# A change to a kernel

A Trainium2 kernel in raw Bass. Each change is traced through the code before it is run; then its result is given, and at the end why.

## The inputs

The reference program's inputs, by name, type and shape:

~~~text
x: float32 [128, 128, 512]
adj: float32 [128, 128]
L0_gnn_Wq: float32 [512, 512]
L0_gnn_bq: float32 [512]
L0_gnn_Wk: float32 [512, 512]
L0_gnn_bk: float32 [512]
L0_gnn_Wv: float32 [512, 512]
L0_gnn_bv: float32 [512]
L0_gnn_Wo: float32 [512, 512]
L0_gnn_bo: float32 [512]
L1_gnn_Wq: float32 [512, 512]
L1_gnn_bq: float32 [512]
L1_gnn_Wk: float32 [512, 512]
L1_gnn_bk: float32 [512]
L1_gnn_Wv: float32 [512, 512]
L1_gnn_bv: float32 [512]
~~~

## The kernel

This version passes the check below. Parts that the changes do not touch are left out, as marked.

~~~python
from contextlib import ExitStack
import concourse.bass as bass
from concourse import mybir
F32 = mybir.dt.float32
F32R = mybir.dt.float32r
ALU = mybir.AluOpType
ACT = mybir.ActivationFunctionType
P = 128
NODES = 128
D = 512
H = 8
HD = D // H
NC = D // P
QB = 4
T = QB * NODES
SCALE = 1.0 / 8.0
EPS = 1e-5
SQ = 32
BLK = P // SQ
MASKED = -1000000000.0
BIG = 3.0e38
FIRST = ["k0", "q0", "v0", "o0"]
SECOND = ["k1", "q1", "v1"]
assert HD * 2 == P and NC * 2 == H and QB * NODES == 512
def adj_resnorm_kernel(nc, x_tok, x_feat, adj, wts, biases, out):
    G = x_feat.shape[0]
    with ExitStack() as ctx:
        def sb(name, shape, dt=F32):
            return ctx.enter_context(nc.sbuf_tensor(name, shape, dt))
        def sem(name):
            return ctx.enter_context(nc.semaphore(name))
        x1_tok = nc.dram_tensor("x1_tok", (G, QB, NODES, D), F32, kind="Internal").ap()
        x1_feat = nc.dram_tensor("x1_feat", (G, QB, P, BLK, NC * SQ), F32, kind="Internal").ap()
        w_next = {n: nc.dram_tensor(f"w_next_{n}", (D, D), F32, kind="Internal").ap() for n in SECOND}
# ... lines 35 to 46 left out
        prob_t = [sb(f"prob_t{b}", [P, BLK, 2 * NC * SQ]) for b in range(QB)]
        at_hi = [sb(f"at_hi{b}", [P, NC, NODES], F32R) for b in range(QB)]
        at_lo = [sb(f"at_lo{b}", [P, NC, NODES], F32R) for b in range(QB)]
        x_res = [sb(f"x_res{b}", [P, D]) for b in range(QB)]
# ... lines 51 to 53 left out
        mask = [sb(f"mask{l}", [P, NODES]) for l in range(2)]
# ... lines 55 to 60 left out
        row_sum = [sb(f"row_sum{b}", [P, 2, NC]) for b in range(QB)]
        inv_sum = [sb(f"inv_sum{b}", [P, 2, NC]) for b in range(QB)]
        norm = sb("norm", [P, QB, 10])
        stats = [norm[:, b, 0:6] for b in range(QB)]
        mean_var = [norm[:, b, 6:8] for b in range(QB)]
        var_eps = [norm[:, b, 8:9] for b in range(QB)]
        rstd = [norm[:, b, 9:10] for b in range(QB)]
        minus_half = sb("minus_half", [P, 1])
        idle = xt_lo[1][:, 0, :]
        first_raw = x_raw + x1_bias
        landing = [t[:].rearrange("p a b c -> p (a b c)") for t in prob] + \
                  [t[:].rearrange("p a b -> p (a b)") for t in prob_t]
        ring = [ctx.enter_context(nc.psum_tensor(f"ring{i}", [P, 512], F32)) for i in range(8)]
        K_BANK = [7, 4, 5, 6]
        V_BANK = [7, 4, 5, 6]
# ... lines 76 to 96 left out
        x_lo_first = sem("x_lo_first")
        x_lo_set = sem("x_lo_set")
        x_in = [sem(f"x_in{b}") for b in range(QB)]
        x_res_set = sem("x_res_set")
        k_done = sem("k_done")
        q_done = sem("q_done")
        v_done = sem("v_done")
        k_set = sem("k_set")
        q_set = sem("q_set")
        v_set = sem("v_set")
        score_done = sem("score_done")
        masked_set = sem("masked_set")
# ... lines 109 to 111 left out
        turned_set = sem("turned_set")
        prob_t_in = [sem(f"prob_t_in{b}") for b in range(QB)]
        att_done = sem("att_done")
        at_hi_set = sem("at_hi_set")
        at_lo_set = sem("at_lo_set")
        wo_done = sem("wo_done")
        at1_blocks_set = sem("at1_blocks_set")
        at1_in = [sem(f"at1_in{b}") for b in range(QB)]
        sum_set = sem("sum_set")
        sum_pool = sem("sum_pool")
        stats_set = sem("stats_set")
        mean_set = sem("mean_set")
        eps_set = sem("eps_set")
        rstd_set = sem("rstd_set")
        ln_set = sem("ln_set")
# ... lines 127 to 129 left out
        x1_tok_out = [sem(f"x1_tok_out{i}") for i in range(2)]
        y_out = [sem(f"y_out{b}") for b in range(QB)]
        X_BEFORE = -2
        LAST = 2 * G - 1
        N0 = QB * G
        def need(eng, semaphore, value):
            if not isinstance(value, int) or value > 0:
                eng.wait_ge(semaphore, value)
        def half(t, h):
            return t[:, 2 * h:2 * h + 2, :].rearrange("p c n -> p (c n)")
        def columns(t, u):
            return t[:, :, P * u:P * (u + 1)]
# ... lines 142 to 147 left out
        def layer_of(quad):
            return quad // G if 0 <= quad < 2 * G else None
        def v_of(quad, b):
            return v_first[quad % 2] if b == 0 else v_other[b - 1]
        END_VALUES = {(LAST - 1, 1): 7, (LAST - 1, 2): 0, (LAST - 1, 3): 1,
                      (LAST, 0): 6, (LAST, 1): 7, (LAST, 2): 1, (LAST, 3): 6}
        END_ATTENTION = {(LAST - 1, 0): 2, (LAST - 1, 1): 3, (LAST - 1, 2): 4, (LAST - 1, 3): 5,
                         (LAST, 0): 0, (LAST, 1): 2, (LAST, 2): 3, (LAST, 3): 4}
        def key_bank(s, m):
            return 4 + m if s == LAST else K_BANK[m]
        def value_bank(s, b):
            return b if s == 0 and b > 0 else END_VALUES.get((s, b), V_BANK[b])
        def att_bank(a, b):
            return END_ATTENTION.get((a, b), b)
        def score_bank(b, e):
            return ring[2 * b + e][:].rearrange("p (c n) -> p c n", c=NC)
        def by_head(t):
            return t.rearrange("p n (e c q) -> p e c n q", e=2, c=NC)
        def raw_of(quad, b):
            return x1[b - 2] if quad >= G + 3 and b >= 2 else x_raw[b % 2]
        def blocks1(a, b):
            return (x_raw + x1)[b] if a == LAST else (x1_bias + x1_turned)[b]
        def res_of(a, b):
            return k_all[:, b, :] if a == LAST else x_res[b][:]
        def turned_of(a, b):
            if a == LAST and b >= 2:
                return prob[b - 2][:].rearrange("p a c n -> p (a c n)").rearrange("p (n k) -> p n k", n=BLK)
            return turned[b % 2][:]
        def attention_turned(a, b):
            rows = q_all[:, b, :] if a == LAST else at_lo[b][:].rearrange("p c n -> p (c n)").bitcast(F32)
            return rows.rearrange("p (r c f) -> p r c f", r=BLK, c=NC)
        def carry_attention(eng, a, b):
            if a == LAST:
                eng.wait_ge(score_done, 2 * QB * (LAST + 1))
            else:
                eng.wait_ge(sum_set, QB * a + b - 3)
            eng.wait_ge(at1_blocks_set, QB * (a - G) + b + 1)
            for n in range(BLK):
                eng.dma_start(attention_turned(a, b)[:, n].rearrange("p c f -> p (c f)"),
                              blocks1(a, b)[n * SQ:(n + 1) * SQ].rearrange("p (n k) -> p n k", n=BLK)
                              ).then_inc(at1_in[b], 16)
        def store_y(eng, a, b):
            eng.wait_ge(ln_set, QB * a + b + 1)
            eng.dma_start(out[a - G, b], blocks1(a, b)[:]).then_inc(y_out[b], 16)
        block = ctx.enter_context(nc.Block())
        @block.sync
        def _(sp):
# ... lines 195 to 220 left out
            def load_res(a, b):
                if a == LAST:
                    sp.wait_ge(score_done, 2 * QB * (LAST + 1))
                else:
                    need(sp, ln_set, QB * a + b - 3)
                if a < G:
                    src = x_tok[a, b]
                else:
                    src = x1_tok[a - G, b]
                    sp.wait_ge(x1_tok_out[b % 2], 16 * (2 * (a - G) + b // 2 + 1))
                sp.dma_start(res_of(a, b), src).then_inc(x_in[b], 16)
            def turn_probs(a, b):
                need(sp, att_done, QB * a + b - 3)
                sp.wait_ge(turned_set, 2 * (QB * a + b) + 2)
                for n in range(BLK):
                    sp.dma_start(prob_t[b][:, n], turned_of(a, b)[n * SQ:(n + 1) * SQ]).then_inc(prob_t_in[b], 16)
# ... lines 237 to 249 left out
                    store_y(sp, f, b)
                if f + 1 < LAST:
                    load_res(f + 1, b)
            def step(s):
                a, f = s - 1, s - 2
                la, lf, nxt = layer_of(a), layer_of(f), layer_of(s + 1)
                early = 4 if s + 1 >= G + 3 else 2
                if nxt is not None:
                    for b in range(early):
                        load_raw(s + 1, b, nxt)
                if la is not None:
                    turn_probs(a, 2)
                if lf is not None:
                    finished(f, 0)
                    finished(f, 1)
                if la is not None:
                    turn_probs(a, 3)
                if nxt is not None:
                    for b in range(early, QB):
                        load_raw(s + 1, b, nxt)
                if lf is not None:
                    finished(f, 2)
                    finished(f, 3)
                if s == G - 1:
                    sp.wait_ge(w_next_out, 16 * 3)
                    sp.wait_ge(k_done, NC * G)
                    for h in range(2):
                        load_next("k1", h)
                if s == G - 1:
                    sp.wait_ge(q_done, NC * G)
                    for h in range(2):
                        load_next("q1", h)
                if s == 0:
                    for n in SECOND:
                        sp.dma_start(w_next[n], wts[n]).then_inc(w_next_out, 16)
                if s == LAST:
                    for b in range(QB):
                        load_res(LAST, b)
                    turn_probs(LAST, 0)
                    carry_attention(sp, a, 0)
                    turn_probs(LAST, 1)
                    turn_probs(LAST, 2)
                    turn_probs(LAST, 3)
                    carry_attention(sp, LAST, 0)
                    carry_attention(sp, LAST, 1)
                    store_y(sp, a, 1)
                    carry_attention(sp, LAST, 3)
                    store_y(sp, a, 3)
                    store_y(sp, LAST, 0)
                    store_y(sp, LAST, 2)
                    return
                if la == 1:
                    carry_attention(sp, a, 0)
                    carry_attention(sp, a, 1)
                turn_probs(s, 0)
                if la == 1:
                    carry_attention(sp, a, 2)
                    carry_attention(sp, a, 3)
                turn_probs(s, 1)
                if s == G - 1:
                    sp.wait_ge(v_done, QB * G)
                    for h in range(2):
                        load_next("v1", h)
# ... lines 313 to 328 left out
                             ).then_inc(rows_in, 16)
            for b in range(QB):
                load_res(0, b)
            for s in range(2 * G):
                step(s)
            for b in range(QB):
                sp.wait_ge(y_out[b], 16 * G)
        @block.tensor
        def _(pe):
            def feature_unit(bank, slot, par, m, done, tok=slice(0, T)):
                cols = slice(m * P, m * P + P)
                for c in range(NC):
# ... lines 341 to 355 left out
            def queries(s, m):
                feature_unit(m, "q", s % 2, m, q_done)
            def values(s, b):
                tok = slice(b * NODES, (b + 1) * NODES)
                token_unit(value_bank(s, b), lambda c: xt_hi[s % 2][:, c, tok], lambda c: xt_lo[s % 2][:, c, tok], "v", v_done)
            def project_out(a, b):
                pe.wait_ge(at_hi_set, QB * a + b + 1)
                pe.wait_ge(at_lo_set, QB * a + b + 1)
                token_unit(b, lambda c: at_hi[b][:, c, :], lambda c: at_lo[b][:, c, :], "o", wo_done)
            def scores(s, b):
                tok = slice(b * NODES, (b + 1) * NODES)
                for c in range(NC):
                    for e in range(2):
                        rows = slice(e * HD, (e + 1) * HD)
                        last = pe.matmul(score_bank(b, e)[:, c, :], q_all[rows, c, tok], k_all[rows, c, tok],
                                         start=True, stop=True)
                        if c == NC - 1:
                            last.then_inc(score_done, 1)
            def attend(a, b):
                pe.wait_ge(prob_t_in[b], 64 * (a + 1))
                pe.wait_ge(v_set, QB * a + b + 1)
                for c in range(NC):
                    for e in range(2):
                        h = 2 * c + e
                        last = pe.matmul(ring[att_bank(a, b)][e * HD:(e + 1) * HD, c * NODES:(c + 1) * NODES],
                                         v_of(a, b)[:, h * HD:(h + 1) * HD], by_head(prob_t[b][:])[:, e, c],
                                         start=True, stop=True)
                last.then_inc(att_done, 1)
# ... lines 384 to 449 left out
                if la == 0:
                    for b in range(QB):
                        project_out(a, b)
            def last_step():
                a = LAST - 1
                masked = 2 * QB * LAST
                pe.wait_ge(x_hi_set, X_BEFORE + QB * LAST + QB)
                pe.wait_ge(x_lo_set, X_BEFORE + QB * LAST + QB)
                for m in range(NC):
                    pe.wait_ge(masked_set, masked - 4 + m + 1)
                    keys(LAST, m)
                for m in range(NC):
                    pe.wait_ge(at1_blocks_set, QB * (a - 1 - G) + m + 1)
                    queries(LAST, m)
                pe.wait_ge(k_set, NC * LAST + NC)
                values(a, 1)
                pe.wait_ge(q_set, NC * LAST + NC)
                scores(LAST, 0)
                scores(LAST, 1)
                scores(LAST, 2)
                pe.wait_ge(v_set, QB * a + 2)
                scores(LAST, 3)
                pe.wait_ge(masked_set, masked + 1)
                values(a, 2)
                pe.wait_ge(masked_set, masked + 2)
                values(a, 3)
                for b in range(QB):
                    pe.wait_ge(masked_set, masked + 3 + b)
                    attend(a, b)
                pe.wait_ge(masked_set, masked + 7)
                values(LAST, 0)
                pe.wait_ge(masked_set, masked + 8)
                values(LAST, 1)
                pe.wait_ge(v_set, QB * a + 3)
                attend(LAST, 0)
                pe.wait_ge(v_set, QB * a + 4)
                values(LAST, 2)
                pe.wait_ge(at1_blocks_set, QB * (a - G) + 1)
                attend(LAST, 1)
                pe.wait_ge(v_set, QB * LAST + 1)
                values(LAST, 3)
                pe.wait_ge(at1_blocks_set, QB * (a - G) + 2)
                attend(LAST, 2)
                pe.wait_ge(at1_blocks_set, QB * (a - G) + 3)
                attend(LAST, 3)
            pe.wait_ge(idle_set, 1)
            for n in range(12):
                last = pe.matmul(ring[0][:], idle[:, 0:P], idle, start=True, stop=True)
# ... lines 498 to 502 left out
        def _(act):
# ... lines 504 to 524 left out
            def queries_out(s, m):
                act.wait_ge(q_done, NC * s + m + 1)
                need(act, score_done, 2 * QB * s)
                act.activation(q_all[:, m, :], ring[m][:], ACT.Identity, bias=bq_col[layer_of(s)][:, m:m + 1]
                               ).then_inc(q_set, 1)
            def values_out(s, b):
                act.wait_ge(v_done, QB * s + b + 1)
                need(act, att_done, QB * (s - 1) + b + 1 if b > 0 else QB * (s - 2) + 1)
                act.activation(v_of(s, b)[:], ring[value_bank(s, b)][:], ACT.Copy).then_inc(v_set, 1)
            def exps(a, b):
                for i in range(2):
                    act.wait_ge(masked_set, 2 * (QB * a + b) + i + 1)
                    for n in range(NC):
                        last = act.activation(prob[b][:, i, n, :], prob[b][:, i, n, :], ACT.Exp,
                                              bias=neg_max[b][:, i, n:n + 1], scale=-1.0,
                                              accum_out=row_sum[b][:, i, n:n + 1])
                    last.then_inc(exp_set, 1)
# ... lines 542 to 546 left out
            def step(s):
                a = s - 1
                lp, la = layer_of(s), layer_of(a)
                if lp is not None:
                    for m in range(NC):
                        keys_out(s, m)
                        if s == 0 and m == 1:
                            first_high(4)
                            first_high(5)
                    for m in range(NC):
                        queries_out(s, m)
                        if s == 0 and m < 2:
                            first_high(6 + m)
                    if s == 0:
                        act.wait_ge(small_in, 16 * 5)
                    values_out(s, 0)
                    exps(s, 0)
                    exps(s, 1)
                for b in range(QB):
                    if la == 0:
                        attention_high(a, b)
                exps(s, 2)
                if s < LAST - 1:
                    values_out(s, 1)
                    values_out(s, 2)
                exps(s, 3)
                if s < LAST - 1:
                    values_out(s, 3)
                if s == G - 1:
                    for i in range(6):
                        second_high(i)
# ... lines 578 to 588 left out
            def last_step():
                a = LAST - 1
                for m in range(NC):
                    keys_out(LAST, m)
                for m in range(NC):
                    queries_out(LAST, m)
                values_out(a, 1)
                exps(LAST, 0)
                exps(LAST, 1)
                values_out(a, 2)
                values_out(a, 3)
                exps(LAST, 2)
                exps(LAST, 3)
                values_out(LAST, 0)
                carry_attention(act, a, 1)
                values_out(LAST, 1)
                carry_attention(act, a, 2)
                values_out(LAST, 2)
                carry_attention(act, a, 3)
                values_out(LAST, 3)
                store_y(act, a, 0)
                carry_attention(act, LAST, 2)
                store_y(act, a, 2)
                store_y(act, LAST, 1)
                store_y(act, LAST, 3)
            for s in range(LAST):
                step(s)
            last_step()
        @block.vector
        def _(dve):
# ... lines 619 to 657 left out
            def mask_scores(s, b, layer):
                need(dve, turned_set, 2 * (QB * s + b) - 6)
                for i in range(2):
                    dve.wait_ge(score_done, 2 * (QB * s + b) + i + 1)
                    for n in range(NC):
                        last = dve.tensor_tensor_reduce(prob[b][:, i, n, :], score_bank(b, i)[:, n, :],
                                                        mask[layer][:], -SCALE, BIG, ALU.add, ALU.min,
                                                        neg_max[b][:, i, n:n + 1])
                    last.then_inc(masked_set, 1)
            def invert_sums(a, b):
                for i in range(2):
                    dve.wait_ge(exp_set, 2 * (QB * a + b) + i + 1)
                    dve.reciprocal(inv_sum[b][:, i, :], row_sum[b][:, i, :]).then_inc(inv_set, 1)
            def turn_blocks(a, b):
                if a == LAST and b >= 2:
                    dve.wait_ge(turned_set, 2 * (QB * a + b) - 2)
                elif b >= 2:
                    dve.wait_ge(prob_t_in[b - 2], 64 * (a + 1))
                else:
                    need(dve, prob_t_in[b + 2], 64 * a)
                for i in range(2):
                    dve.wait_ge(norm_set, 2 * (QB * a + b) + i + 1)
                    dve.transpose(by_head(turned_of(a, b))[:, i],
                                  prob[b][:, i].rearrange("p h (n k) -> p h n k", k=SQ)).then_inc(turned_set, 1)
            def attention_low(a, b):
                dve.wait_ge(at_hi_set, QB * a + b + 1)
                dve.tensor_tensor(at_lo[b][:].rearrange("p c n -> p (c n)"), ring[b][:],
                                  at_hi[b][:].rearrange("p c n -> p (c n)").bitcast(F32), ALU.subtract
                                  ).then_inc(at_lo_set, 1)
# ... lines 687 to 690 left out
            def turn_attention(a, b):
                dve.wait_ge(att_done, QB * a + b + 1)
                if a == LAST:
                    dve.wait_ge(x_lo_set, X_BEFORE + QB * (a + 1))
                elif a > G:
                    dve.wait_ge(y_out[b], 16 * (a - G))
                elif b < 2:
                    dve.wait_ge(x1_tok_out[b], 16 * 2 * G)
                else:
                    dve.wait_ge(x1_feat_out[b - 2], 64 * 2 * G)
                dve.transpose(blocks1(a, b)[:].rearrange("p (n c f) -> p c n f", n=BLK, c=NC),
                              ring[att_bank(a, b)][:].rearrange("p (c q n) -> p c n q", c=NC, n=BLK)).then_inc(at1_blocks_set, 1)
            def residual1(a, b):
                dve.wait_ge(at1_in[b], 64 * (a - G + 1))
                dve.wait_ge(x_in[b], 16 * (a + 1))
                total = res_of(a, b).rearrange("p (c r f) -> p r c f", c=NC, r=BLK)
                dve.tensor_tensor(total, attention_turned(a, b), total, ALU.add).then_inc(sum_set, 1)
            def statistics(a, b, summed, value):
                done = QB * a + b + 1
                dve.wait_ge(summed, value)
                dve.bn_stats(stats[b], res_of(a, b)).then_inc(stats_set, 1)
                dve.wait_ge(stats_set, done)
                dve.bn_aggr(mean_var[b], stats[b]).then_inc(mean_set, 1)
                dve.wait_ge(mean_set, done)
                dve.tensor_scalar(var_eps[b], mean_var[b][:, 1:2], EPS, None, ALU.add).then_inc(eps_set, 1)
            def normalise(a, b):
                done = QB * a + b + 1
                dve.wait_ge(rstd_set, done)
                if a < G:
                    need(dve, x1_turned_set, done - 2)
                    need(dve, x1_bias_set, done - 2)
                    rows = x1[b % 2]
                else:
                    dve.wait_ge(at1_in[b], 64 * (a - G + 1))
                    rows = blocks1(a, b)
                dve.tensor_scalar(rows[:], res_of(a, b), mean_var[b][:, 0:1], rstd[b],
                                  ALU.subtract, ALU.mult).then_inc(ln_set, 1)
            def turn_x1(a, b):
                dve.wait_ge(ln_set, QB * a + b + 1)
                need(dve, x1_feat_out[b % 2], 64 * (2 * a + b // 2))
                dve.transpose(x1_turned[b % 2][:], x1[b % 2][:]).then_inc(x1_turned_set, 1)
            def finish_start(f, b):
                if layer_of(f) == 0:
                    residual0(f, b)
                else:
                    residual1(f, b)
                statistics(f, b, sum_set, QB * f + b + 1)
            def finish_end(f, b):
                normalise(f, b)
                if layer_of(f) == 0:
                    turn_x1(f, b)
            def end_of_program():
                a = LAST - 1
                for b in range(3):
                    mask_scores(LAST, b, 1)
                invert_sums(LAST, 0)
                mask_scores(LAST, 3, 1)
                invert_sums(LAST, 1)
                turn_blocks(LAST, 0)
                turn_attention(a, 0)
                turn_blocks(LAST, 1)
                turn_attention(a, 1)
                invert_sums(LAST, 2)
                turn_attention(a, 2)
                turn_attention(a, 3)
                turn_blocks(LAST, 2)
                invert_sums(LAST, 3)
                finish_start(a, 0)
                turn_blocks(LAST, 3)
                turn_attention(LAST, 0)
                finish_end(a, 0)
                statistics(a, 1, sum_pool, 1)
                turn_attention(LAST, 1)
                finish_end(a, 1)
                statistics(a, 2, sum_pool, 2)
                finish_end(a, 2)
                turn_attention(LAST, 2)
                turn_attention(LAST, 3)
                statistics(a, 3, sum_pool, 3)
                statistics(LAST, 0, sum_pool, 4)
                finish_end(a, 3)
                statistics(LAST, 1, sum_pool, 5)
                finish_end(LAST, 0)
                residual1(LAST, 2)
                statistics(LAST, 2, sum_set, QB * a + 2)
                finish_end(LAST, 1)
                residual1(LAST, 3)
                statistics(LAST, 3, sum_set, QB * a + 3)
                finish_end(LAST, 2)
                finish_end(LAST, 3)
            def step(s):
                a, f = s - 1, s - 2
                lp, la, lf = layer_of(s), layer_of(a), layer_of(f)
                if lf is not None:
                    finish_start(f, 0)
                    finish_start(f, 1)
                if la is not None:
                    invert_sums(a, 3)
                    turn_blocks(a, 2)
                if lf is not None:
                    finish_end(f, 0)
                    finish_end(f, 1)
                    finish_start(f, 2)
                    finish_start(f, 3)
                if la is not None:
                    turn_blocks(a, 3)
                if lf is not None:
                    finish_end(f, 2)
                    finish_end(f, 3)
                if s == 0:
                    first_low(6)
                    first_low(7)
                if s + 1 <= LAST:
                    for b in range(QB if s > 0 else 2):
                        x_high(s + 1, b, raw_of(s + 1, b))
                if s == LAST:
                    end_of_program()
                    return
                if lp is not None:
                    mask_scores(s, 0, lp)
                    mask_scores(s, 1, lp)
                    mask_scores(s, 2, lp)
                    invert_sums(s, 0)
                    mask_scores(s, 3, lp)
                    if s == 0:
                        x_high(1, 2, raw_of(1, 2))
                        x_high(1, 3, raw_of(1, 3))
                    invert_sums(s, 1)
                for b in range(QB):
                    if la == 0:
                        attention_low(a, b)
                    elif la == 1:
                        turn_attention(a, b)
                    if lp is not None and b == 1:
                        turn_blocks(s, 0)
                if lp is not None:
                    turn_blocks(s, 1)
                    invert_sums(s, 2)
                if s == 0:
                    add_bias_product()
                if s == G - 1:
                    for i in range(6):
                        second_low(i)
# ... lines 834 to 850 left out
        def _(pool):
# ... lines 852 to 855 left out
            def add_out_bias(a, b):
                pool.wait_ge(x_in[b], 16 * (a + 1))
                pool.tensor_tensor(x_res[b][:], x_res[b][:], bo_row[:], ALU.add).then_inc(x_res_set, 1)
            def normalise_probs(s, b):
                for i in range(2):
                    pool.wait_ge(inv_set, 2 * (QB * s + b) + i + 1)
                    pool.tensor_tensor(prob[b][:, i], prob[b][:, i],
                                       inv_sum[b][:, i, :].unsqueeze(2).to_broadcast([P, NC, NODES]), ALU.mult
                                       ).then_inc(norm_set, 1)
            def residual1(a, b):
                pool.wait_ge(at1_in[b], 64 * (a - G + 1))
                pool.wait_ge(x_in[b], 16 * (a + 1))
                total = res_of(a, b).rearrange("p (c r f) -> p r c f", c=NC, r=BLK)
                pool.tensor_tensor(total, attention_turned(a, b), total, ALU.add).then_inc(sum_pool, 1)
            def inverse_deviation(a, b):
                pool.wait_ge(eps_set, QB * a + b + 1)
                need(pool, ln_set, QB * a + b - 3)
                pool.tensor_tensor(rstd[b], var_eps[b], minus_half[:], ALU.pow).then_inc(rstd_set, 1)
            def add_value_bias(a, b):
                pool.wait_ge(ln_set, QB * a + b + 1)
                need(pool, x1_tok_out[b % 2], 16 * (2 * a + b // 2))
                pool.tensor_tensor(x1_bias[b % 2][:], x1[b % 2][:], bv1_row[:], ALU.add).then_inc(x1_bias_set, 1)
            def step(s):
                a, f = s - 1, s - 2
                lp, la, lf = layer_of(s), layer_of(a), layer_of(f)
                if lf is not None:
                    inverse_deviation(f, 0)
                    inverse_deviation(f, 1)
                if la is not None:
                    normalise_probs(a, 3)
                if lf == 0:
                    add_value_bias(f, 0)
                    add_value_bias(f, 1)
                if lf is not None:
                    inverse_deviation(f, 2)
                    inverse_deviation(f, 3)
                if lf == 0:
                    add_value_bias(f, 2)
                    add_value_bias(f, 3)
                if s == 0:
                    pool.wait_ge(idle_done, 1)
                if s + 1 <= LAST:
                    for b in range(QB):
                        x_low(s + 1, b, raw_of(s + 1, b))
                if s == 0:
                    pool.wait_ge(rows_in, 16 * 2)
                if s == 1:
                    pool.wait_ge(bo_set, 1)
                if la == 0:
                    for b in range(QB):
                        add_out_bias(a, b)
                if lp is not None:
                    normalise_probs(s, 0)
                    normalise_probs(s, 1)
                    normalise_probs(s, 2)
# ... lines 911 to 914 left out
            for s in range(2 * G):
                step(s)
            a = LAST - 1
            normalise_probs(LAST, 3)
            inverse_deviation(a, 0)
            residual1(a, 1)
            residual1(a, 2)
            inverse_deviation(a, 1)
            residual1(a, 3)
            inverse_deviation(a, 2)
            residual1(LAST, 0)
            inverse_deviation(a, 3)
            residual1(LAST, 1)
            for b in range(QB):
                inverse_deviation(LAST, b)
def kernel(**inputs):
    import numpy as np
    import concourse.bacc as bacc
# ... lines 933 to 954 left out
    aps = {n: nc.dram_tensor(n, a.shape, mybir.dt.from_np(a.dtype), kind="ExternalInput").ap()
           for n, a in arrays.items()}
    out = nc.dram_tensor("out", (quads, QB, NODES, D), F32, kind="ExternalOutput").ap()
# ... lines 958 to 962 left out
~~~

## The check

Each version is built for the chip and then run in the instruction-level simulator with its race detector on. The run must end, and the outputs must be finite and agree with the reference within bounds. A version can fail by a data race, a semaphore race, a deadlock, NaN or inf, wrong values, a read of memory that it has not written, or a refusal by the build. The simulator fills memory that was never written with NaN and refuses most reads of bytes that still belong to an earlier tile.

## Change 1, to the kernel above

~~~diff
--- before.py
+++ after.py
@@ -61,10 +61,7 @@
         row_sum = [sb(f"row_sum{b}", [P, 2, NC]) for b in range(QB)]
         inv_sum = [sb(f"inv_sum{b}", [P, 2, NC]) for b in range(QB)]
         norm = sb("norm", [P, QB, 10])
-        stats = [norm[:, b, 0:6] for b in range(QB)]
-        mean_var = [norm[:, b, 6:8] for b in range(QB)]
-        var_eps = [norm[:, b, 8:9] for b in range(QB)]
-        rstd = [norm[:, b, 9:10] for b in range(QB)]
+        norm_last = mask[0][:, 0:QB * 10].rearrange("p (b n) -> p b n", b=QB)
         minus_half = sb("minus_half", [P, 1])
         idle = xt_lo[1][:, 0, :]
         first_raw = x_raw + x1_bias
@@ -97,6 +94,7 @@
         x_lo_first = sem("x_lo_first")
         x_lo_set = sem("x_lo_set")
         x_in = [sem(f"x_in{b}") for b in range(QB)]
+        x_last_in = [sem(f"x_last_in{b}") for b in range(QB)]
         x_res_set = sem("x_res_set")
         k_done = sem("k_done")
         q_done = sem("q_done")
@@ -117,6 +115,7 @@
         wo_done = sem("wo_done")
         at1_blocks_set = sem("at1_blocks_set")
         at1_in = [sem(f"at1_in{b}") for b in range(QB)]
+        at1_last_in = [sem(f"at1_last_in{b}") for b in range(QB)]
         sum_set = sem("sum_set")
         sum_pool = sem("sum_pool")
         stats_set = sem("stats_set")
@@ -135,6 +134,16 @@
         def need(eng, semaphore, value):
             if not isinstance(value, int) or value > 0:
                 eng.wait_ge(semaphore, value)
+        def norm_of(a, b):
+            return norm_last[:, b, :] if a == LAST else norm[:, b, :]
+        def stats(a, b):
+            return norm_of(a, b)[:, 0:6]
+        def mean_var(a, b):
+            return norm_of(a, b)[:, 6:8]
+        def var_eps(a, b):
+            return norm_of(a, b)[:, 8:9]
+        def rstd(a, b):
+            return norm_of(a, b)[:, 9:10]
         def half(t, h):
             return t[:, 2 * h:2 * h + 2, :].rearrange("p c n -> p (c n)")
         def columns(t, u):
@@ -149,10 +158,13 @@
             return quad // G if 0 <= quad < 2 * G else None
         def v_of(quad, b):
             return v_first[quad % 2] if b == 0 else v_other[b - 1]
-        END_VALUES = {(LAST - 1, 1): 7, (LAST - 1, 2): 0, (LAST - 1, 3): 1,
-                      (LAST, 0): 6, (LAST, 1): 7, (LAST, 2): 1, (LAST, 3): 6}
-        END_ATTENTION = {(LAST - 1, 0): 2, (LAST - 1, 1): 3, (LAST - 1, 2): 4, (LAST - 1, 3): 5,
-                         (LAST, 0): 0, (LAST, 1): 2, (LAST, 2): 3, (LAST, 3): 4}
+        END_VALUES = {(LAST - 1, 1): 4, (LAST - 1, 2): 7, (LAST - 1, 3): 0,
+                      (LAST, 0): 3, (LAST, 1): 4, (LAST, 2): 5, (LAST, 3): 7}
+        END_ATTENTION = {(LAST - 1, 0): 5, (LAST - 1, 1): 6, (LAST - 1, 2): 1, (LAST - 1, 3): 2,
+                         (LAST, 0): 6, (LAST, 1): 0, (LAST, 2): 1, (LAST, 3): 2}
+        END_ROWS = [3, 0, 2, 1]
+        def number(a, b):
+            return QB * a + (END_ROWS.index(b) if a == LAST else b) + 1
         def key_bank(s, m):
             return 4 + m if s == LAST else K_BANK[m]
         def value_bank(s, b):
@@ -161,6 +173,8 @@
             return END_ATTENTION.get((a, b), b)
         def score_bank(b, e):
             return ring[2 * b + e][:].rearrange("p (c n) -> p c n", c=NC)
+        def by_query(t):
+            return t.rearrange("p n (q e c) -> p e c n q", e=2, c=NC)
         def by_head(t):
             return t.rearrange("p n (e c q) -> p e c n q", e=2, c=NC)
         def raw_of(quad, b):
@@ -185,9 +199,28 @@
             for n in range(BLK):
                 eng.dma_start(attention_turned(a, b)[:, n].rearrange("p c f -> p (c f)"),
                               blocks1(a, b)[n * SQ:(n + 1) * SQ].rearrange("p (n k) -> p n k", n=BLK)
-                              ).then_inc(at1_in[b], 16)
+                              ).then_inc(at1_last_in[b] if a == LAST else at1_in[b], 16)
+        def wait_residual(eng, a, b):
+            if a == LAST:
+                eng.wait_ge(x_last_in[b], 16)
+            else:
+                eng.wait_ge(x_in[b], 16 * (a + 1))
+        def load_rows(eng, a, b):
+            eng.wait_ge(ln_set, QB * a + b - 3)
+            eng.wait_ge(x1_tok_out[b % 2], 16 * (2 * (a - G) + b // 2 + 1))
+            eng.dma_start(x_res[b][:], x1_tok[a - G, b]).then_inc(x_in[b], 16)
+        def carry_probs(eng, a, b, blocks):
+            eng.wait_ge(att_done, QB * a + b - 3)
+            eng.wait_ge(turned_set, 2 * (QB * a + b) + 2)
+            for n in blocks:
+                eng.dma_start(prob_t[b][:, n], turned_of(a, b)[n * SQ:(n + 1) * SQ]).then_inc(prob_t_in[b], 16)
+        def wait_carried(eng, a, b):
+            if a == LAST:
+                eng.wait_ge(at1_last_in[b], 64)
+            else:
+                eng.wait_ge(at1_in[b], 64 * (a - G + 1))
         def store_y(eng, a, b):
-            eng.wait_ge(ln_set, QB * a + b + 1)
+            eng.wait_ge(ln_set, number(a, b))
             eng.dma_start(out[a - G, b], blocks1(a, b)[:]).then_inc(y_out[b], 16)
         block = ctx.enter_context(nc.Block())
         @block.sync
@@ -228,7 +261,7 @@
                 else:
                     src = x1_tok[a - G, b]
                     sp.wait_ge(x1_tok_out[b % 2], 16 * (2 * (a - G) + b // 2 + 1))
-                sp.dma_start(res_of(a, b), src).then_inc(x_in[b], 16)
+                sp.dma_start(res_of(a, b), src).then_inc(x_last_in[b] if a == LAST else x_in[b], 16)
             def turn_probs(a, b):
                 need(sp, att_done, QB * a + b - 3)
                 sp.wait_ge(turned_set, 2 * (QB * a + b) + 2)
@@ -250,6 +283,27 @@
                     store_y(sp, f, b)
                 if f + 1 < LAST:
                     load_res(f + 1, b)
+            def last_step():
+                a = LAST - 1
+                turn_probs(a, 2)
+                carry_attention(sp, a, 0)
+                carry_attention(sp, a, 1)
+                turn_probs(a, 3)
+                for b in range(QB):
+                    load_res(LAST, b)
+                store_y(sp, a, 0)
+                carry_attention(sp, a, 2)
+                carry_probs(sp, LAST, 0, range(BLK))
+                carry_probs(sp, LAST, 1, range(BLK))
+                carry_probs(sp, LAST, 2, range(BLK))
+                carry_probs(sp, LAST, 3, (2, 3))
+                carry_attention(sp, a, 3)
+                carry_attention(sp, LAST, 0)
+                carry_attention(sp, LAST, 1)
+                store_y(sp, a, 1)
+                store_y(sp, a, 3)
+                store_y(sp, LAST, 0)
+                store_y(sp, LAST, 1)
             def step(s):
                 a, f = s - 1, s - 2
                 la, lf, nxt = layer_of(a), layer_of(f), layer_of(s + 1)
@@ -282,22 +336,6 @@
                 if s == 0:
                     for n in SECOND:
                         sp.dma_start(w_next[n], wts[n]).then_inc(w_next_out, 16)
-                if s == LAST:
-                    for b in range(QB):
-                        load_res(LAST, b)
-                    turn_probs(LAST, 0)
-                    carry_attention(sp, a, 0)
-                    turn_probs(LAST, 1)
-                    turn_probs(LAST, 2)
-                    turn_probs(LAST, 3)
-                    carry_attention(sp, LAST, 0)
-                    carry_attention(sp, LAST, 1)
-                    store_y(sp, a, 1)
-                    carry_attention(sp, LAST, 3)
-                    store_y(sp, a, 3)
-                    store_y(sp, LAST, 0)
-                    store_y(sp, LAST, 2)
-                    return
                 if la == 1:
                     carry_attention(sp, a, 0)
                     carry_attention(sp, a, 1)
@@ -329,8 +367,9 @@
                              ).then_inc(rows_in, 16)
             for b in range(QB):
                 load_res(0, b)
-            for s in range(2 * G):
+            for s in range(LAST):
                 step(s)
+            last_step()
             for b in range(QB):
                 sp.wait_ge(y_out[b], 16 * G)
         @block.tensor
@@ -450,6 +489,14 @@
                 if la == 0:
                     for b in range(QB):
                         project_out(a, b)
+            def attend_tokens(a, b):
+                pe.wait_ge(prob_t_in[b], 64 * (a + 1))
+                pe.wait_ge(v_set, QB * a + b + 1)
+                for h in range(H):
+                    last = pe.matmul(ring[att_bank(a, b)][:, h * HD:(h + 1) * HD],
+                                     by_query(prob_t[b][:]).rearrange("p e c n q -> p e c (n q)")[:, h % 2, h // 2],
+                                     v_of(a, b)[:, h * HD:(h + 1) * HD], start=True, stop=True)
+                last.then_inc(att_done, 1)
             def last_step():
                 a = LAST - 1
                 masked = 2 * QB * LAST
@@ -461,37 +508,44 @@
                 for m in range(NC):
                     pe.wait_ge(at1_blocks_set, QB * (a - 1 - G) + m + 1)
                     queries(LAST, m)
+                    if m == 1:
+                        pe.wait_ge(k_set, NC * LAST + 1)
+                        values(a, 1)
+                        pe.wait_ge(k_set, NC * LAST + 3)
+                        attend(a, 0)
+                        attend(a, 1)
                 pe.wait_ge(k_set, NC * LAST + NC)
-                values(a, 1)
+                values(a, 2)
                 pe.wait_ge(q_set, NC * LAST + NC)
                 scores(LAST, 0)
                 scores(LAST, 1)
+                pe.wait_ge(at1_blocks_set, QB * (a - G) + 1)
                 scores(LAST, 2)
-                pe.wait_ge(v_set, QB * a + 2)
+                pe.wait_ge(at1_blocks_set, QB * (a - G) + 2)
+                pe.wait_ge(v_set, QB * a + 3)
                 scores(LAST, 3)
                 pe.wait_ge(masked_set, masked + 1)
-                values(a, 2)
+                values(a, 3)
                 pe.wait_ge(masked_set, masked + 2)
-                values(a, 3)
-                for b in range(QB):
-                    pe.wait_ge(masked_set, masked + 3 + b)
-                    attend(a, b)
+                attend(a, 2)
+                pe.wait_ge(masked_set, masked + 3)
+                attend(a, 3)
+                pe.wait_ge(masked_set, masked + 4)
+                values(LAST, 0)
+                pe.wait_ge(masked_set, masked + 5)
+                values(LAST, 1)
+                pe.wait_ge(masked_set, masked + 6)
+                values(LAST, 2)
                 pe.wait_ge(masked_set, masked + 7)
-                values(LAST, 0)
+                attend(LAST, 0)
                 pe.wait_ge(masked_set, masked + 8)
-                values(LAST, 1)
-                pe.wait_ge(v_set, QB * a + 3)
-                attend(LAST, 0)
+                values(LAST, 3)
                 pe.wait_ge(v_set, QB * a + 4)
-                values(LAST, 2)
-                pe.wait_ge(at1_blocks_set, QB * (a - G) + 1)
                 attend(LAST, 1)
-                pe.wait_ge(v_set, QB * LAST + 1)
-                values(LAST, 3)
-                pe.wait_ge(at1_blocks_set, QB * (a - G) + 2)
+                pe.wait_ge(at1_blocks_set, QB * (a - G) + 3)
                 attend(LAST, 2)
-                pe.wait_ge(at1_blocks_set, QB * (a - G) + 3)
-                attend(LAST, 3)
+                pe.wait_ge(at1_blocks_set, QB * (a - G) + 4)
+                attend_tokens(LAST, 3)
             pe.wait_ge(idle_set, 1)
             for n in range(12):
                 last = pe.matmul(ring[0][:], idle[:, 0:P], idle, start=True, stop=True)
@@ -531,8 +585,8 @@
                 act.wait_ge(v_done, QB * s + b + 1)
                 need(act, att_done, QB * (s - 1) + b + 1 if b > 0 else QB * (s - 2) + 1)
                 act.activation(v_of(s, b)[:], ring[value_bank(s, b)][:], ACT.Copy).then_inc(v_set, 1)
-            def exps(a, b):
-                for i in range(2):
+            def exps(a, b, halves=(0, 1)):
+                for i in halves:
                     act.wait_ge(masked_set, 2 * (QB * a + b) + i + 1)
                     for n in range(NC):
                         last = act.activation(prob[b][:, i, n, :], prob[b][:, i, n, :], ACT.Exp,
@@ -590,27 +644,33 @@
                 a = LAST - 1
                 for m in range(NC):
                     keys_out(LAST, m)
-                for m in range(NC):
-                    queries_out(LAST, m)
+                queries_out(LAST, 0)
+                store_y(act, a - 1, 0)
+                store_y(act, a - 1, 1)
+                queries_out(LAST, 1)
                 values_out(a, 1)
+                store_y(act, a - 1, 2)
+                store_y(act, a - 1, 3)
+                for b in range(QB):
+                    load_rows(act, a, b)
+                queries_out(LAST, 2)
+                queries_out(LAST, 3)
+                values_out(a, 2)
                 exps(LAST, 0)
-                exps(LAST, 1)
-                values_out(a, 2)
+                exps(LAST, 1, (0,))
                 values_out(a, 3)
+                exps(LAST, 1, (1,))
                 exps(LAST, 2)
                 exps(LAST, 3)
                 values_out(LAST, 0)
-                carry_attention(act, a, 1)
                 values_out(LAST, 1)
-                carry_attention(act, a, 2)
                 values_out(LAST, 2)
-                carry_attention(act, a, 3)
+                carry_probs(act, LAST, 3, (0, 1))
                 values_out(LAST, 3)
-                store_y(act, a, 0)
+                store_y(act, a, 2)
                 carry_attention(act, LAST, 2)
-                store_y(act, a, 2)
-                store_y(act, LAST, 1)
                 store_y(act, LAST, 3)
+                store_y(act, LAST, 2)
             for s in range(LAST):
                 step(s)
             last_step()
@@ -677,7 +737,7 @@
                     need(dve, prob_t_in[b + 2], 64 * a)
                 for i in range(2):
                     dve.wait_ge(norm_set, 2 * (QB * a + b) + i + 1)
-                    dve.transpose(by_head(turned_of(a, b))[:, i],
+                    dve.transpose((by_query if (a, b) == (LAST, 3) else by_head)(turned_of(a, b))[:, i],
                                   prob[b][:, i].rearrange("p h (n k) -> p h n k", k=SQ)).then_inc(turned_set, 1)
             def attention_low(a, b):
                 dve.wait_ge(at_hi_set, QB * a + b + 1)
@@ -701,29 +761,36 @@
                 dve.transpose(blocks1(a, b)[:].rearrange("p (n c f) -> p c n f", n=BLK, c=NC),
                               ring[att_bank(a, b)][:].rearrange("p (c q n) -> p c n q", c=NC, n=BLK)).then_inc(at1_blocks_set, 1)
             def residual1(a, b):
-                dve.wait_ge(at1_in[b], 64 * (a - G + 1))
-                dve.wait_ge(x_in[b], 16 * (a + 1))
+                wait_carried(dve, a, b)
+                wait_residual(dve, a, b)
                 total = res_of(a, b).rearrange("p (c r f) -> p r c f", c=NC, r=BLK)
                 dve.tensor_tensor(total, attention_turned(a, b), total, ALU.add).then_inc(sum_set, 1)
+            def add_attention(a, b):
+                dve.wait_ge(att_done, QB * a + b + 1)
+                wait_residual(dve, a, b)
+                dve.tensor_tensor(res_of(a, b), ring[att_bank(a, b)][:], res_of(a, b), ALU.add).then_inc(sum_set, 1)
             def statistics(a, b, summed, value):
-                done = QB * a + b + 1
+                done = number(a, b)
                 dve.wait_ge(summed, value)
-                dve.bn_stats(stats[b], res_of(a, b)).then_inc(stats_set, 1)
+                dve.bn_stats(stats(a, b), res_of(a, b)).then_inc(stats_set, 1)
                 dve.wait_ge(stats_set, done)
-                dve.bn_aggr(mean_var[b], stats[b]).then_inc(mean_set, 1)
+                dve.bn_aggr(mean_var(a, b), stats(a, b)).then_inc(mean_set, 1)
                 dve.wait_ge(mean_set, done)
-                dve.tensor_scalar(var_eps[b], mean_var[b][:, 1:2], EPS, None, ALU.add).then_inc(eps_set, 1)
+                dve.tensor_scalar(var_eps(a, b), mean_var(a, b)[:, 1:2], EPS, None, ALU.add).then_inc(eps_set, 1)
             def normalise(a, b):
-                done = QB * a + b + 1
+                done = number(a, b)
                 dve.wait_ge(rstd_set, done)
                 if a < G:
                     need(dve, x1_turned_set, done - 2)
                     need(dve, x1_bias_set, done - 2)
                     rows = x1[b % 2]
                 else:
-                    dve.wait_ge(at1_in[b], 64 * (a - G + 1))
+                    if (a, b) == (LAST, 3):
+                        dve.wait_ge(x_lo_set, X_BEFORE + QB * (a + 1))
+                    else:
+                        wait_carried(dve, a, b)
                     rows = blocks1(a, b)
-                dve.tensor_scalar(rows[:], res_of(a, b), mean_var[b][:, 0:1], rstd[b],
+                dve.tensor_scalar(rows[:], res_of(a, b), mean_var(a, b)[:, 0:1], rstd(a, b),
                                   ALU.subtract, ALU.mult).then_inc(ln_set, 1)
             def turn_x1(a, b):
                 dve.wait_ge(ln_set, QB * a + b + 1)
@@ -741,43 +808,42 @@
                     turn_x1(f, b)
             def end_of_program():
                 a = LAST - 1
+                turn_attention(a, 0)
+                turn_attention(a, 1)
+                finish_start(a, 0)
+                finish_start(a, 1)
+                finish_end(a, 0)
                 for b in range(3):
                     mask_scores(LAST, b, 1)
                 invert_sums(LAST, 0)
                 mask_scores(LAST, 3, 1)
+                turn_attention(a, 2)
                 invert_sums(LAST, 1)
                 turn_blocks(LAST, 0)
-                turn_attention(a, 0)
+                turn_attention(a, 3)
+                finish_end(a, 1)
+                invert_sums(LAST, 2)
                 turn_blocks(LAST, 1)
-                turn_attention(a, 1)
-                invert_sums(LAST, 2)
-                turn_attention(a, 2)
-                turn_attention(a, 3)
+                residual1(a, 2)
                 turn_blocks(LAST, 2)
                 invert_sums(LAST, 3)
-                finish_start(a, 0)
+                statistics(a, 2, sum_set, QB * a + 3)
                 turn_blocks(LAST, 3)
                 turn_attention(LAST, 0)
-                finish_end(a, 0)
-                statistics(a, 1, sum_pool, 1)
+                finish_end(a, 2)
                 turn_attention(LAST, 1)
-                finish_end(a, 1)
-                statistics(a, 2, sum_pool, 2)
-                finish_end(a, 2)
                 turn_attention(LAST, 2)
-                turn_attention(LAST, 3)
-                statistics(a, 3, sum_pool, 3)
-                statistics(LAST, 0, sum_pool, 4)
+                finish_start(a, 3)
                 finish_end(a, 3)
-                statistics(LAST, 1, sum_pool, 5)
+                add_attention(LAST, 3)
+                statistics(LAST, 3, sum_set, QB * a + 5)
+                statistics(LAST, 0, sum_pool, 1)
+                finish_end(LAST, 3)
+                statistics(LAST, 2, sum_pool, 2)
                 finish_end(LAST, 0)
-                residual1(LAST, 2)
-                statistics(LAST, 2, sum_set, QB * a + 2)
+                statistics(LAST, 1, sum_pool, 3)
+                finish_end(LAST, 2)
                 finish_end(LAST, 1)
-                residual1(LAST, 3)
-                statistics(LAST, 3, sum_set, QB * a + 3)
-                finish_end(LAST, 2)
-                finish_end(LAST, 3)
             def step(s):
                 a, f = s - 1, s - 2
                 lp, la, lf = layer_of(s), layer_of(a), layer_of(f)
@@ -863,14 +929,15 @@
                                        inv_sum[b][:, i, :].unsqueeze(2).to_broadcast([P, NC, NODES]), ALU.mult
                                        ).then_inc(norm_set, 1)
             def residual1(a, b):
-                pool.wait_ge(at1_in[b], 64 * (a - G + 1))
-                pool.wait_ge(x_in[b], 16 * (a + 1))
+                wait_carried(pool, a, b)
+                wait_residual(pool, a, b)
                 total = res_of(a, b).rearrange("p (c r f) -> p r c f", c=NC, r=BLK)
                 pool.tensor_tensor(total, attention_turned(a, b), total, ALU.add).then_inc(sum_pool, 1)
             def inverse_deviation(a, b):
-                pool.wait_ge(eps_set, QB * a + b + 1)
-                need(pool, ln_set, QB * a + b - 3)
-                pool.tensor_tensor(rstd[b], var_eps[b], minus_half[:], ALU.pow).then_inc(rstd_set, 1)
+                pool.wait_ge(eps_set, number(a, b))
+                if a < LAST:
+                    need(pool, ln_set, QB * a + b - 3)
+                pool.tensor_tensor(rstd(a, b), var_eps(a, b), minus_half[:], ALU.pow).then_inc(rstd_set, 1)
             def add_value_bias(a, b):
                 pool.wait_ge(ln_set, QB * a + b + 1)
                 need(pool, x1_tok_out[b % 2], 16 * (2 * a + b // 2))
@@ -904,7 +971,7 @@
                 if la == 0:
                     for b in range(QB):
                         add_out_bias(a, b)
-                if lp is not None:
+                if s < LAST:
                     normalise_probs(s, 0)
                     normalise_probs(s, 1)
                     normalise_probs(s, 2)
@@ -915,18 +982,19 @@
             for s in range(2 * G):
                 step(s)
             a = LAST - 1
-            normalise_probs(LAST, 3)
             inverse_deviation(a, 0)
-            residual1(a, 1)
-            residual1(a, 2)
             inverse_deviation(a, 1)
-            residual1(a, 3)
+            for b in range(QB):
+                normalise_probs(LAST, b)
             inverse_deviation(a, 2)
+            inverse_deviation(a, 3)
             residual1(LAST, 0)
-            inverse_deviation(a, 3)
+            residual1(LAST, 2)
+            inverse_deviation(LAST, 3)
+            inverse_deviation(LAST, 0)
             residual1(LAST, 1)
-            for b in range(QB):
-                inverse_deviation(LAST, b)
+            inverse_deviation(LAST, 2)
+            inverse_deviation(LAST, 1)
 def kernel(**inputs):
     import numpy as np
     import concourse.bacc as bacc
~~~

### Trace

1. The hunks, in order.
 - `norm_last` is 40 columns of `mask[0]`; `stats`, `mean_var`, `var_eps` and `rstd` become functions of (a, b).
 - New semaphores `x_last_in[b]` and `at1_last_in[b]`.
 - New bank tables `END_VALUES` and `END_ATTENTION`; `END_ROWS = [3, 0, 2, 1]` with `number`; the view `by_query`.
 - New helpers `wait_residual`, `load_rows`, `carry_probs`, `wait_carried`.
 - SP gets its own `last_step`; ACT takes the a-1 stores, the `x_res` loads and half of `carry_probs(LAST, 3)`.
 - PE moves `attend(a, 0..1)` and `values(a, 1)` among the queries, and adds `attend_tokens`.
 - DVE and Pool reorder their ends; `add_attention` reads PSUM directly.

2. `norm_last`: does anything still need `mask[0]`? The printed reader is `mask[layer]`. Layer 0 ends at s = G-1, and the end calls `mask_scores(LAST, b, 1)`. The first write is `bn_stats(stats(LAST, 3), ...)`, on the engine that read the mask, many semaphore waits later. Pool's `rstd` write follows `eps_set`. 40 of 128 columns fit. The code that fills the mask is left out, but it must precede the layer-0 reads.

3. `number`: LAST rows get QB*LAST + 1 for b=3, +2 for b=0, +3 for b=2, +4 for b=1. DVE statistics run a0, a1, a2, a3, L3, L0, L2, L1. `finish_end` has the same order, and so does Pool's `inverse_deviation`. The counters `stats_set`, `mean_set`, `eps_set`, `rstd_set` and `ln_set` therefore agree. `sum_set` gains a0, a1, a2, a3, L3, matching the waits up to QB*a+5. `sum_pool` gains L0, L2, L1, matching waits 1, 2, 3.

4. PE banks, first part. Keys of LAST lie in 4..7.
 - `values(a,1)` goes to bank 4 after `k_set` NC*LAST+1, so key 0 has been read.
 - `attend(a,0)` and `attend(a,1)` go to 5 and 6 after +3.
 - `values(a,2)` goes to 7 after +4.
 - `scores(LAST,0)` and `scores(LAST,1)` take 0..3 after all `q_set`.
 - `scores(LAST,2)` takes 4 and 5. Bank 4 was read, because `attend(a,1)` waited `v_set` QB*a+2; bank 5 waits `at1_blocks_set` QB*(a-G)+1.
 - `scores(LAST,3)` takes 6 and 7, with +2 and `v_set` QB*a+3.

5. PE banks, second part. `masked_set` masked+j frees bank j-1.
 - `values(a,3)` to 0 after +1; `attend(a,2)` to 1 after +2; `attend(a,3)` to 2 after +3.
 - `values(LAST,0..2)` to 3, 4, 5 after +4, +5, +6; `attend(LAST,0)` to 6 after +7; `values(LAST,3)` to 7 after +8.
 - `attend(LAST,1)` to 0 after `v_set` QB*a+4; `attend(LAST,2)` to 1 after blocks +3; `attend_tokens` to 2 after blocks +4.
 The Trainium skill's PSUM page makes two engines on one bank and quadrant an error; each reuse above has its wait.

6. Could the early attends deadlock? `attend(a,1)` needs `v_set` QB*a+2. ACT reaches `values_out(a,1)` after `store_y(act, a-1, 0)` and `(a-1, 1)`, which need DVE's `finish_end(f, 0..1)`. Those come in `step(LAST)` and depend on Pool's `inverse_deviation(f, ...)` and on carries already issued at step LAST-1. ACT's `load_rows` needs `ln_set` through (a-1, 3), also before `end_of_program`. DVE's `turn_attention(a,b)` needs `y_out[b]` of a-1, now issued by ACT, with 0 and 1 ahead of `values_out(a,1)`. No cycle here.

7. DVE next runs `finish_start(a,0)` and `(a,1)` before any mask. Their carries stand early in SP's `last_step`, before `load_res(LAST)`, which waits for all scores. Had they come after it, there would be a cycle: `scores(LAST,0..3)` need banks only, yet SP would still pass. The order as written is safer still. `finish_end(a,0)` needs Pool's `inverse_deviation(a,0)`, the first Pool instruction after the steps. SP's later `store_y(a,0)` is therefore free.

8. The rest of the end. `turn_blocks(LAST,0)` needs `prob_t_in[2]` at 64*LAST, from SP's first call, and `(LAST,1)` needs `prob_t_in[3]`, from its fourth. `residual1(a,2)` needs `carry_attention(sp,a,2)`, which needs `turn_attention(a,2)`, earlier on DVE. `turn_blocks(LAST,3)` precedes every attention of LAST, so ACT's `carry_probs(LAST,3,(0,1))` before `values_out(LAST,3)` cannot block itself. `finish_start(a,3)` needs SP's `carry_attention(a,3)`, behind `carry_probs(LAST,3,(2,3))`, whose turn is done. `finish_end(LAST,3)` needs Pool past `residual1(LAST,2)`, fed by ACT's `carry_attention(LAST,2)` after `store_y(a,2)`; DVE has finished (a,2).

9. Can one semaphore's DMAs be confused? The DMA page says completion is not FIFO per issuing engine. `x_last_in` and `at1_last_in` separate LAST from a, whose transfers may overlap. `prob_t_in[3]` gets two blocks from SP and two from ACT, but the only later wait asks for 64*(LAST+1), all four. Earlier waits for 64*LAST, in `attend(a,3)` and `turn_blocks(LAST,1)`, lie behind the `att_done` and `turned_set` waits of `carry_probs`. `y_out` totals are tested after every store by 16*G. For a-1, G is taken large enough for layer 1, as `G + 3` suggests; a smaller G is not decided by the printed lines.

10. `by_query`: is the arithmetic right? The inner 256 columns become (q e c), strides 8, 4, 1. `turn_blocks(LAST,3)` writes [p, c, n, q] with strides 1, 256, 8. The row DMA copies 256 contiguous values per block, so the layout survives. In `attend_tokens`, n stride 256 equals 32*8, so `(n q)` merges into 128 columns with step 8. Head h = 2c+e picks e = h%2, c = h//2, as `attend` does. lhsT.T @ rhs gives 128 queries by 64 features at column h*64. Each head has its own columns and nothing accumulates, so clearing the bank's bits eight times is harmless.

11. Does the token order match? `turn_attention` reads column j = 4q+n and the DMA puts it at row 4q+n = j, so the older path also yields row j = 32*block + q. Feature c*128 + e*64 + f equals h*64 + f. `add_attention` adds the same values in the same places; one PSUM and one SBUF input are legal for VectorE.

12. `normalise(LAST,3)` writes `x1[1]` without a carry; `x_lo_set` for all LAST rows protects the raw read. `prob[1]` as destination waits `turned_set` 2*QB*LAST+4, so `(LAST,1)` was read. `k_all` as destination waits for all scores. `v_other` overwrites wait `att_done` QB*a+b+1.

13. Weighing: no fault followed from the printed lines. The riskiest new access is the token-major attention in bank 2, with its step-8 stationary operand; bank reuse is closed by `pe.wait_ge(at1_blocks_set, QB * (a - G) + 4)`, and the layout by the strides. Left-out parts such as `finished` and `keys_out` remain unseen. The version should pass.

Verdict before the run: it passes the check (chance of passing: 80 in 100).

### Result

The version passed the check. It also gave the right result on a Trainium2 chip.

## Why change 1 passed

A near version failed with a semaphore race:

~~~text
SemaphoreRace: SP (I-4700) increments semaphore 139:x_in0 from 1008 to 1024 and is not ordered after DVE (I-37000)'s wait for it >= 1008, which can be met by Activation (I-26963) (incremented it to 1008) and also by this update: on hardware the wait may pass after either.
~~~

From that version to this one:

~~~diff
--- before.py
+++ after.py
@@ -95,4 +95,5 @@
         x_lo_set = sem("x_lo_set")
         x_in = [sem(f"x_in{b}") for b in range(QB)]
+        x_last_in = [sem(f"x_last_in{b}") for b in range(QB)]
         x_res_set = sem("x_res_set")
         k_done = sem("k_done")
@@ -200,4 +201,9 @@
                               blocks1(a, b)[n * SQ:(n + 1) * SQ].rearrange("p (n k) -> p n k", n=BLK)
                               ).then_inc(at1_last_in[b] if a == LAST else at1_in[b], 16)
+        def wait_residual(eng, a, b):
+            if a == LAST:
+                eng.wait_ge(x_last_in[b], 16)
+            else:
+                eng.wait_ge(x_in[b], 16 * (a + 1))
         def load_rows(eng, a, b):
             eng.wait_ge(ln_set, QB * a + b - 3)
@@ -256,5 +262,5 @@
                     src = x1_tok[a - G, b]
                     sp.wait_ge(x1_tok_out[b % 2], 16 * (2 * (a - G) + b // 2 + 1))
-                sp.dma_start(res_of(a, b), src).then_inc(x_in[b], 16)
+                sp.dma_start(res_of(a, b), src).then_inc(x_last_in[b] if a == LAST else x_in[b], 16)
             def turn_probs(a, b):
                 need(sp, att_done, QB * a + b - 3)
@@ -757,10 +763,10 @@
             def residual1(a, b):
                 wait_carried(dve, a, b)
-                dve.wait_ge(x_in[b], 16 * (a + 1))
+                wait_residual(dve, a, b)
                 total = res_of(a, b).rearrange("p (c r f) -> p r c f", c=NC, r=BLK)
                 dve.tensor_tensor(total, attention_turned(a, b), total, ALU.add).then_inc(sum_set, 1)
             def add_attention(a, b):
                 dve.wait_ge(att_done, QB * a + b + 1)
-                dve.wait_ge(x_in[b], 16 * (a + 1))
+                wait_residual(dve, a, b)
                 dve.tensor_tensor(res_of(a, b), ring[att_bank(a, b)][:], res_of(a, b), ALU.add).then_inc(sum_set, 1)
             def statistics(a, b, summed, value):
@@ -925,5 +931,5 @@
             def residual1(a, b):
                 wait_carried(pool, a, b)
-                pool.wait_ge(x_in[b], 16 * (a + 1))
+                wait_residual(pool, a, b)
                 total = res_of(a, b).rearrange("p (c r f) -> p r c f", c=NC, r=BLK)
                 pool.tensor_tensor(total, attention_turned(a, b), total, ALU.add).then_inc(sum_pool, 1)
~~~

It holds because each end-of-run load counts on its own semaphore. ACT's `load_rows(act, a, b)` fills `x_res[b]` and adds 16 to `x_in[b]`. SP's `load_res(LAST, b)` fills `k_all[:, b, :]` and now adds to `x_last_in[b]`; `wait_residual` picks the matching one.

In the near version both added to `x_in[b]`. The message's 1008 is 16*63, so a = 62 and LAST = 63; SP's update to 1024 belongs to LAST. SP's load waits for `score_done`, not for DVE's residual of (a, 0), so nothing puts it after DVE's wait for 1008. That is the message's rule: the wait must not be reachable by one update and also by another that is not ordered after it. The Trainium skill's DMA page gives the chip side: a load's 16 counts arrive per engine, so two loads in flight on one semaphore can meet a wait before the first has landed. DVE could then add stale `x_res[0]` (not run).

The kernel before the change also shared `x_in`, but SP issued both loads. The page says completion is not FIFO per issuing engine, so that alone is no guarantee on a chip. The version shown ran right on one.

The trace in hindsight. The forecast was right. Step 9 decided it: it states that `x_last_in` separates LAST from a, whose transfers may overlap; the near version shares `x_in` and fails. Step 13 ranked the bank 2 attention as riskiest, where no run failed.

Step 7 is false in "there would be a cycle": `load_res(LAST, b)` waits for `score_done`, the LAST scores wait for `at1_blocks_set` only up to QB*(a-G)+2, and DVE runs `turn_attention(a, 0)` and `(a, 1)` before `finish_start(a, 0)`, so SP would pass. The other counts recompute.

Step 9's doubt about a small G is settled: 1008 and 1024 give LAST = 63 and G = 32. Step 2 rested on left-out lines: the `mask` fill.

To carry over. When a change moves one of two DMA loads that share a semaphore to another issuing engine, and the two can be in flight together, check that every wait for the earlier count is ordered before the later load's increment, or give the later load its own semaphore.
